# A change to a kernel

A Trainium2 kernel in raw Bass. Each change is traced through the code before it is run; then its result is given, and at the end why.

## The inputs

From the reference program:

~~~python
kernel_name = 'mk_xattn_ffn_d1_seqx_r4_ae4b90'
~~~

The reference program's inputs, by name, type and shape:

~~~text
x: float32 [4, 512, 512]
ctx_512: float32 [4, 512, 128]
L0_xattn_W0: float32 [8, 128, 64]
L0_xattn_a_self0: float32 [8, 64]
L0_xattn_a_neigh0: float32 [8, 64]
L0_xattn_b0: float32 [8, 64]
L0_xattn_W1: float32 [8, 512, 64]
L0_xattn_a_self1: float32 [8, 64]
L0_xattn_a_neigh1: float32 [8, 64]
L0_xattn_b1: float32 [8, 64]
L0_ffn_W1: float32 [2048, 512]
L0_ffn_W2: float32 [512, 2048]
~~~

## The kernel

This version passes the check below. Parts that the changes do not touch are left out, as marked.

~~~python
import concourse.bass as bass
from concourse import mybir
from contextlib import ExitStack
FP32 = mybir.dt.float32
FP16 = mybir.dt.float16
BF16 = mybir.dt.bfloat16
ALU = mybir.AluOpType
ACT = mybir.ActivationFunctionType
AX = mybir.AxisListType
P = 128
G, N, F_IN = 4, 512, 128
H, F_OUT = 8, 64
D = H * F_OUT
FF = 2048
RT = N // P
NT = G * RT
KD = D // P
KF = FF // P
FC = FF // D
HK = KF // 2
# ... lines 21 to 25 left out
ROUND16 = 1536.0
class Chain:
    def __init__(self, eng, sem, base=0):
        self.eng, self.sem, self.base, self.n = eng, sem, base, 0
# ... lines 30 to 32 left out
    def add(self, ins):
        self.n += 1
        ins.then_inc(self.sem, 1)
def general_attention(nc, A, x2, ident, sb, pb, sem):
# ... lines 37 to 40 left out
    hT = sb("gp_hT", [P, KD, N], FP32)
    W = [sb("gp_gat_w0", [P, 1, D], FP32), sb("gp_gat_w1", [P, KD, D], FP32)]
# ... lines 43 to 69 left out
    const_in, x_in, t_out, t_in = sem("g_const_in"), sem("g_x_in"), sem("g_t_out"), sem("g_t_in")
    chain, v_ready, var_ready, rstd_ready, mask_ready = (sem(s) for s in (
        "g_chain", "g_v_ready", "g_var_ready", "g_rstd_ready", "g_mask_ready"))
# ... lines 73 to 80 left out
    with nc.Block() as block:
# ... lines 82 to 106 left out
        def _(pe):
# ... lines 108 to 110 left out
            with pe.Fori(0, G) as g:
                pe.wait_ge(x_in, 32 * g + 32)
                for l in range(2):
                    XT = ctxT if l == 0 else hT
# ... lines 115 to 274 left out
def feed_forward(nc, A, x2, wq, wdeq, ident16, sb, pb, sem):
# ... lines 276 to 292 left out
    hid = sb("gp_hidden", [P, 2, FF], FP32)
    ham = sb("gp_h_absmax", [P, 2, 4], FP32)
# ... lines 295 to 298 left out
    ps_1 = [pb(f"gp_ps_1_{i}", [P, D], FP32) for i in range(2)]
    ps_h = [pb(f"gp_ps_h_{i}", [P, HK * P], FP16) for i in range(2)]
    ps_2 = pb("gp_ps_2", [P, D], FP32)
    half_set, chain, xvar, xrstd, xq, xdq_ready = (sem(s) for s in (
        "f_half_set", "f_chain", "f_xvar", "f_xrstd", "f_xq", "f_xdq"))
    xT, xqT_ready, f1, silu, hq, hT, hqT_a, hqT_b, f2, outr = (sem(s) for s in (
        "f_xT", "f_xqT", "f_f1", "f_silu", "f_hq", "f_hT", "f_hqT_a", "f_hqT_b", "f_f2", "f_out"))
    stored = [sem(f"f_stored{i}") for i in range(2)]
    with nc.Block() as block:
# ... lines 308 to 323 left out
        def _(pe):
# ... lines 325 to 336 left out
            def hidden(n, j, first=False):
                pe.wait_ge(xqT_ready, n + 1)
                for c in range(FC):
                    if not (first and c < 2):
                        pe.wait_ge(silu, FC * n + c - 1)
                    for kc in range(KD):
                        last = nc.tensor.matmul(ps_1[c % 2][:], xqT[:, j, kc, :], w1q[:, kc, c * D:(c + 1) * D],
                                                start=(kc == 0), stop=(kc == KD - 1))
                    last.then_inc(f1, 1)
            def project(n, j, first=False):
# ... lines 347 to 349 left out
                for c in range(HK):
                    last = nc.tensor.transpose(ps_h[0][:, c * P:(c + 1) * P], h16[:, j, c * P:(c + 1) * P], ident16[:])
# ... lines 352 to 354 left out
                for c in range(HK):
                    last = nc.tensor.transpose(ps_h[1][:, c * P:(c + 1) * P],
# ... lines 357 to 361 left out
                for kc in range(KF):
                    if kc == HK:
                        pe.wait_ge(hqT_b, n + 1)
                    last = nc.tensor.matmul(ps_2[:], hqT[:, j, kc, :], w2q[:, kc, :],
# ... lines 366 to 388 left out
        def _(act):
# ... lines 390 to 404 left out
            def copy_hT(n, j):
                act.wait_ge(hT, 2 * n + 1)
                if not (isinstance(n, int) and n < 2):
                    act.wait_ge(f2, n - 1)
                nc.scalar.activation(hqT[:, j, 0:HK].rearrange("p c n -> p (c n)"), ps_h[0][:], ACT.Copy,
                                     bias=-ROUND16).then_inc(hqT_a, 1)
# ... lines 411 to 431 left out
        def _(dve):
            def dequant_x():
                nc.vector.tensor_scalar(xdq[:], xan[:], wdeq[:, 0:1], None, ALU.mult).then_inc(xdq_ready, 1)
            PER_X, PER_T = RT * 4 + 1 + 4, 4
            def prepare_x(g, link):
# ... lines 437 to 449 left out
                for t in range(RT):
                    link.add(nc.vector.tensor_reduce(xam[:, t:t + 1], xc[:, t, :], AX.X, ALU.max,
                                                     apply_absolute_value=True))
# ... lines 453 to 461 left out
                for t in range(RT):
                    qv = q16[:, g % 2, t, :] if isinstance(g, int) else \
                        q16[:, bass.ds(g % 2, 1), t, :].rearrange("p o d -> p (o d)")
                    last = nc.vector.tensor_scalar(qv, xc[:, t, :], xA[:, t:t + 1], ROUND16, ALU.mult, ALU.add)
                last.then_inc(xq, 1)
            def round_h(n, j, link, first=False):
                dve.wait_ge(silu, FC * (n + 1))
                link(nc.vector.tensor_reduce(ham[:, j, 0:1], hid[:, j, :], AX.X, ALU.max, apply_absolute_value=True))
                link(nc.vector.tensor_scalar(ham[:, j, 1:2], ham[:, j, 0:1], QMIN_SCALE, 1.0 / QMAX, ALU.max, ALU.mult))
                link(nc.vector.reciprocal(ham[:, j, 2:3], ham[:, j, 1:2]))
                link(nc.vector.tensor_scalar(ham[:, j, 3:4], ham[:, j, 1:2], wdeq[:, 1:2], None, ALU.mult))
                if not first:
                    dve.wait_ge(hT, 2 * (n - 1))
                nc.vector.tensor_scalar(h16[:, j, :], hid[:, j, :], ham[:, j, 2:3], ROUND16,
                                        ALU.mult, ALU.add).then_inc(hq, 1)
            def copy_hT(n, j, first=False):
                dve.wait_ge(hT, 2 * n + 2)
                if not first:
                    dve.wait_ge(f2, n - 1)
                nc.vector.tensor_scalar(hqT[:, j, HK:KF].rearrange("p c n -> p (c n)"), ps_h[1][:], -ROUND16, None,
                                        ALU.add).then_inc(hqT_b, 1)
            def result(n, j, first=False):
                dve.wait_ge(f2, n + 1)
                if not first:
                    dve.wait_ge(stored[j], 8 * (n - j))
                xv = x2[:, n, :] if isinstance(n, int) else x2[:, bass.ds(n, 1), :].rearrange("p o d -> p (o d)")
                nc.vector.scalar_tensor_tensor(out=res[:, j, :], in0=ps_2[:], scalar=ham[:, j, 3:4], in1=xv,
                                               op0=ALU.mult, op1=ALU.add).then_inc(outr, 1)
# ... lines 490 to 501 left out
            per_g, base = RT * PER_T + PER_X, link.n
# ... lines 503 to 521 left out
def wait(eng, sem, value):
    if not isinstance(value, int) or value > 0:
        eng.wait_ge(sem, value)
# ... lines 525 to 528 left out
def one_neighbour(nc, A, wq, wdeq, ident, ident16, verdict, sb, pb, sem):
    NS = 6
    PC = FF
    X = sb("x_all", [P, NT, D], FP32)
    raw = sb("w_raw", [P, NS, PC], FP32)
    slot = [[0, 1, 2, 3], [4, 5, 0, 1]]
    w16 = sb("w_rounded", [P, 2, PC], FP16)
# ... lines 536 to 538 left out
    ones = sb("ones", [P, P], FP32)
    w0 = sb("w0", [P, D], FP32)
    w1 = sb("w1", [P, KD, D], FP32)
    b0T = sb("b0T", [P, KD], FP32)
# ... lines 543 to 547 left out
    idx = sb("idx", [P, NT, 1], mybir.dt.uint32)
    idx2 = sb("idx2", [P, NT, 1], mybir.dt.uint32)
    cg = sb("ctx_gathered", [P, RT, F_IN], FP32)
    yT = sb("yT", [P, N], FP32)
    E = sb("elu_exp", [P, 2, D], FP32)
    hT = sb("hT", [P, KD, N], FP32)
    gb = sb("gat_out", [P, 2, D], FP32)
    junk = sb("squares", [P, D], FP32)
# ... lines 556 to 566 left out
    nhalf = sb("neg_half", [P, 2], FP32)
    phalf = sb("half", [P, 64], FP32)
    rest = sb("wait_carrier", [P, 1], FP32)
# ... lines 570 to 575 stand in the diff
    b1h = h16[0:96, 0, 0:2 * D].bitcast(BF16).rearrange("p (k d) -> p k d", k=2)
    hqT = sb("hqT", [P, 2, KF, P], BF16)
    res = sb("result", [P, 2, D], FP32)
    norms = sb("norms", [P, 10], FP32)
    rown = sb("ctx_norms", [P, NT], FP32)
# ... lines 581 to 586 stand in the diff
    slack = sb("slack", [P, 1], FP32)
    a_row, b0_row = raw[0:1, 4, :], raw[0:1, 5, 0:D]
    ps_x = pb("ps_x", [P, D], FP16)
    ps_1 = [pb(f"ps_1_{i}", [P, D], FP32) for i in range(2)]
    ps_h = [pb(f"ps_h_{i}", [P, HK * P], FP16) for i in range(2)]
    ps_2 = pb("ps_2", [P, D], FP32)
    ps_g = [pb(f"ps_g{i}", [P, D], FP32) for i in range(2)]
    idx_dram = nc.dram_tensor("idx_scratch", [NT * P, 1], mybir.dt.uint32)
    idx_v = idx_dram.ap().rearrange("(g p t) o -> p g (t o)", g=G, t=RT)
    ctx_rows = A["ctx"].rearrange("g n f -> (g n) f")
    x_v = A["x"].rearrange("g (p t) d -> p g (t d)", t=RT)
    out_v = A["out"].rearrange("g (p t) d -> p g (t d)", t=RT)
    ff_v = [A["ff1"].rearrange("(c p) f -> p c f", p=P), A["ff2"].rearrange("(c p) d -> p c d", p=P)]
# ... lines 600 to 616 stand in the diff
            def load_x(g):
                sp.dma_start(X[:, g * RT:(g + 1) * RT, :].rearrange("p t d -> p (t d)"), x_v[:, g, :]).then_inc(x_in[g], 16)
            def load_piece(i, c):
                dst, src = raw[:, slot[i][c], :], ff_v[i]
                n = KD if i == 0 else KF
                src = src[:, c * n // KD:(c + 1) * n // KD, :].rearrange("p c f -> p (c f)") if i == 0 else \
                    src[:, c * n // KD:(c + 1) * n // KD, :]
                if i:
                    dst = dst.rearrange("p (c f) -> p c f", f=D)
                sp.dma_start(dst, src).then_inc(ff_in[i][c], 16)
            load_x(0)
            sp.dma_start(w0[:], A["w0"]).then_inc(w0_in, 16)
# ... lines 629 to 644 stand in the diff
            sp.wait_ge(rounded, KD + 2)
            sp.dma_start(a_row, A["a_flat"]).then_inc(row_in, 16)
            sp.dma_start(b0_row, A["b0row"]).then_inc(row_in, 16)
            with sp.Fori(0, G) as g:
                for t in range(RT):
                    j = t % 2
                    sp.wait_ge(outr, RT * g + t + 1)
                    sp.dma_start(out_v[:, bass.ds(g, 1), t * D:(t + 1) * D], res[:, j:j + 1, :]).then_inc(stored[j], 16)
            for j in range(2):
                sp.wait_ge(stored[j], 16 * (NT // 2))
        @block.gpsimd
        def _(pool):
            for n, i in enumerate((ident, ident16)):
                nc.gpsimd.memset(i[:], 0.0).then_inc(id_set, 1)
                pool.wait_ge(id_set, 2 * n + 1)
# ... lines 660 to 681 stand in the diff
            def add_x(n, j):
                pool.wait_ge(g1_done, n + 1)
                x = at(X, n)
                nc.gpsimd.tensor_tensor(x, x, gb[:, j, :], ALU.add).then_inc(x2_done, 1)
            def root(m):
                pool.wait_ge(xvar, m + 1)
                nc.gpsimd.tensor_tensor(xrs[:], xve[:], nhalf[:], ALU.pow).then_inc(xrstd, 1)
            second_places(0)
# ... lines 690 to 705 stand in the diff
            nc.gpsimd.tensor_tensor(rms[:], rms[:], phalf[:, 0:NT], ALU.pow).then_inc(pow2_out, 1)
        @block.tensor
        def _(pe):
# ... lines 709 to 725 stand in the diff
                    if t == 0:
                        pe.wait_ge(h0_done, KD * (g + 1))
                    if t >= 2:
                        pe.wait_ge(g1_done, RT * g + t - 1)
                    ps = ps_g[(t + 1) % 2]
                    nc.tensor.matmul(ps[:], sel[:], b1p[:], start=True, stop=False)
                    for c in range(KD):
                        last = nc.tensor.matmul(ps[:], hT[:, c, t * P:(t + 1) * P], w1[:, c, :],
                                                start=False, stop=(c == KD - 1))
                    last.then_inc(g1_mm, 1)
            def transpose_x(n, i):
                if i % 2 == 0:
                    pe.wait_ge(xq, n // 2 + 1 if isinstance(n, int) else (n - i) // 2 + i // 2 + 1)
                wait(pe, xqT_ready, n)
                for c in range(KD):
                    last = nc.tensor.transpose(ps_x[:, c * P:(c + 1) * P],
                                               q16[:, i // 2, i % 2, c * P:(c + 1) * P], ident16[:])
                last.then_inc(xT, 1)
            w1q = wq[0][:].rearrange("p (c f) -> p c f", c=KD)
# ... lines 745 to 750 stand in the diff
                        last = nc.tensor.matmul(ps_1[c % 2][:], xqT[:, j, kc, :], w1q[:, kc, c * D:(c + 1) * D],
                                                start=(kc == 0), stop=(kc == KD - 1))
                    last.then_inc(f1, 1)
            def transpose_h(n, j):
                pe.wait_ge(hq, n + 1)
                for b, copied in enumerate((hqT_a, hqT_b)):
                    wait(pe, copied, n)
                    for c in range(HK):
                        k = b * HK + c
# ... lines 760 to 813 stand in the diff
                act.wait_ge(ff_in[i][c], 16)
                wait(act, asq_done, KD * i + c)
                nc.scalar.activation(hid[:, 1, :], raw[:, slot[i][c], :], ACT.Abs,
                                     accum_out=wsums[:, i, c:c + 1]).then_inc(asq_done, 1)
            def round_piece(i, c):
                n = KD * i + c
# ... lines 820 to 832 stand in the diff
                    nc.scalar.activation(E[:, (t + 1) % 2, :], ps_g[(t + 1) % 2][:], ACT.Exp).then_inc(e1, 1)
            def squares(g):
                act.wait_ge(x_in[g], 16)
                for t in range(RT):
                    n = RT * g + t
                    wait(act, sq_done, n)
                    nc.scalar.activation(junk[:], X[:, n, :], ACT.Square,
                                         accum_out=sumsq[:, n:n + 1]).then_inc(sq_done, 1)
            def copy_xT(n, j):
                act.wait_ge(xT, n + 1)
                wait(act, f1, FC * (n - 1))
                nc.scalar.activation(xqT[:, j].rearrange("p c n -> p (c n)"), ps_x[:], ACT.Copy,
                                     bias=-ROUND16).then_inc(xqT_ready, 1)
            def silus(n, i):
                if i % 2 == 0:
                    act.wait_ge(xdq_ready, (n - i) // 2 + i // 2 + 1)
                wait(act, hq, n - 1)
                for c in range(FC):
                    act.wait_ge(f1, FC * n + c + 1)
                    nc.scalar.activation(hid[:, i % 2, c * D:(c + 1) * D], ps_1[c % 2][:], ACT.Silu,
                                         scale=xdq[:, i // 2, i % 2:i % 2 + 1]).then_inc(silu, 1)
            def copy_hT(n, j):
                act.wait_ge(hTt, 2 * n + 1)
# ... lines 856 to 905 stand in the diff
                link(nc.vector.max(top[:, n, :], X[:, n, :]))
                link(nc.vector.max_index(place[:, n % 2, :], top[:, n, :], X[:, n, :]))
                nc.vector.tensor_scalar(idx[:, n, :], place[:, n % 2, 0:1], float(N - 1), float(n // RT * N),
                                        ALU.min, ALU.add).then_inc(idx_ready, 1)
            def split_b1():
                dve.wait_ge(b_in, 32)
                link(nc.vector.memset(sel[:], 0.0))
                for k in range(3):
                    last = nc.vector.memset(sel[32 * k:32 * k + 1, :], 1.0)
                last.then_inc(sel_set, 1)
# ... lines 916 to 922 left out
            def weight_scale(i):
                dve.wait_ge(asq_done, KD * (i + 1))
                nc.vector.tensor_reduce(wsum[:, i:i + 1], wsums[:, i, :], AX.X, ALU.add).then_inc(summed, 2)
                dve.wait_ge(wtotal, i + 1)
# ... lines 927 to 945 stand in the diff
                    n = RT * g + t
                    k = (t + 1) % 2
                    dve.wait_ge(e1, n + 1)
                    link(nc.vector.tensor_scalar(E[:, k, :], E[:, k, :], 1.0, -1.0, ALU.min, ALU.add))
                    wait(dve, x2_done, n - 1)
                    nc.vector.tensor_tensor(gb[:, t % 2, :], ps_g[k][:], E[:, k, :], ALU.max).then_inc(g1_done, 1)
            def statistics(g, q):
                dve.wait_ge(x2_done, RT * g + 2 * q + 2)
                for t in range(2):
                    link.add(nc.vector.bn_stats(xst[:, t, :], at(X, RT * g + 2 * q + t)))
                dve.wait_ge(chain, link.base + link.n)
# ... lines 957 to 959 left out
                dve.wait_ge(chain, link.base + link.n)
# ... lines 961 to 964 left out
                dve.wait_ge(chain, link.base + link.n)
                link(nc.vector.tensor_reduce(xam[:], xc[:], AX.X, ALU.max, apply_absolute_value=True))
            def round_x(g, q):
                dve.wait_ge(xrstd, 2 * g + q + 1)
                link(nc.vector.tensor_tensor(xan[:], xam[:], xrs[:], ALU.mult))
                link(nc.vector.tensor_scalar(xan[:], xan[:], QMIN_SCALE, 1.0 / QMAX, ALU.max, ALU.mult))
                link(nc.vector.reciprocal(xiv[:], xan[:]))
                link(nc.vector.tensor_tensor(xA[:], xiv[:], xrs[:], ALU.mult))
                wait(dve, silu, FC * (RT * (g - 1) + 2 * q + 2))
                nc.vector.tensor_scalar(xdq[:, q, :], xan[:], wdeq[:, 0:1], None, ALU.mult).then_inc(xdq_ready, 1)
                for t in range(2):
                    last = nc.vector.tensor_scalar(q16[:, q, t, :], xc[:, t, :], xA[:, t:t + 1], ROUND16,
# ... lines 977 to 987 stand in the diff
            def copy_hT(n, j):
                dve.wait_ge(hTt, 2 * n + 2)
                wait(dve, f2, n - 1)
# ... lines 991 to 1026 stand in the diff
                dve.wait_ge(n_mm, 1)
                link.add(nc.vector.memset(sq0[:, 10:16], 0.0))
                link.add(nc.vector.memset(sq0[:, 48:64], 0.0))
                link.add(nc.vector.tensor_reduce(sq0[:, 0:1], ps_g[1][0:1, 0:P], AX.X, ALU.max))
                link(nc.vector.tensor_copy(sq0[:, 2:10], ps_g[0][0:1, 1:9]))
                link.add(nc.vector.tensor_copy(sq0[:, 10:11], ps_g[0][0:1, 0:1]))
                link(nc.vector.tensor_scalar(rms[:], sumsq[:], 1.0 / N, EPS, ALU.mult, ALU.add))
                dve.sem_inc(pow_in, 1)
                dve.sem_inc(pow2_in, 1)
            def bound_rest():
# ... lines 1037 to 1049 left out
            def row_slack():
# ... lines 1051 to 1055 left out
                link(nc.vector.tensor_scalar(far[:, 0, :], far[:, 0, :], 2.0 ** -19, None, ALU.mult))
                link(nc.vector.scalar_tensor_tensor(out=far[:, 0, :], in0=rms[:], scalar=bnd[:], in1=far[:, 0, :],
                                                    op0=ALU.mult, op1=ALU.add))
                link(nc.vector.tensor_tensor(far[:, 1, :], top[:, :, 0], top[:, :, 1], ALU.subtract))
                link(nc.vector.tensor_tensor(far[:, 1, :], far[:, 1, :], far[:, 0, :], ALU.subtract))
                nc.vector.tensor_reduce(slack[:], far[:, 1, :], AX.X, ALU.min).then_inc(v_in, 1)
            link = Chain(dve, chain)
            link.add(nc.vector.memset(ones[:], 1.0))
            dve.wait_ge(chain, link.n)
            dve.sem_inc(ones_set, 1)
            dve.wait_ge(x_in[0], 16)
# ... lines 1067 to 1107 stand in the diff
        def scope(c):
            return (lambda n, s, d: c.enter_context(nc.sbuf_tensor(n, s, d)),
                    lambda n, s, d: c.enter_context(nc.psum_tensor(n, s, d)),
                    lambda n: c.enter_context(nc.semaphore(n)))
        sb, pb, sem = scope(ctx)
        ident = sb("ident", [P, P], FP32)
        ident16 = sb("ident16", [P, P], FP16)
        verdict = sb("verdict", [1, 1], mybir.dt.int32)
        wq = [sb("w1q", [P, KD * FF], BF16), sb("w2q", [P, KF * D], BF16)]
        wdeq = sb("w_dequant", [P, 2], FP32)
# ... lines 1118 to 1154 left out
~~~

## The check

Each version is built for the chip and then run in the instruction-level simulator with its race detector on. The run must end, and the outputs must be finite and agree with the reference within bounds. A version can fail by a data race, a semaphore race, a deadlock, NaN or inf, wrong values, a read of memory that it has not written, or a refusal by the build. The simulator fills memory that was never written with NaN and refuses most reads of bytes that still belong to an earlier tile.

## Change 1, to the kernel above

~~~diff
--- before.py
+++ after.py
@@ -570,6 +570,7 @@
     q16 = sb("x_rounded", [P, 2, 2, D], FP16)
     xqT = sb("xqT", [P, 2, KD, P], BF16)
     hid = sb("hidden", [P, 2, FF], FP32)
+    hmx = sb("h_chunk_max", [P, FC], FP32)
     ham = sb("h_absmax", [P, 2, 4], FP32)
     h16 = sb("h_rounded", [P, 2, FF], FP16)
     b1r = hid[0:96, 0, 0:2 * D].rearrange("p (k d) -> p k d", k=2)
@@ -581,6 +582,7 @@
     sq0 = sb("squared_row", [1, 64], FP32)
     rt0 = sb("root_row", [1, 64], FP32)
     small = sb("small", [1, 16], FP32)
+    warm = sb("warm", [1, 2], FP32)
     bnd = sb("bound", [P, 1], FP32)
     rms = sb("rms", [P, NT], FP32)
     far = sb("far", [P, 2, NT], FP32)
@@ -600,17 +602,24 @@
     names = ("id_set ones_set sel_set half_set chain summed wtotal scaled rounded clipped wq_done idx_ready "
              "b1_ready yT_mm yT_cp h0_mm e0 h0_done g1_mm e1 g1_done sq_done x2_done xvar xrstd xq xdq_ready "
              "xT xqT_ready f1 silu hq hTt hqT_a hqT_b f2 outr asq_done norm_sq norm_ready n_mm pow_in pow_out "
-             "c_ready c_mm v_in v_mm verdict_ready pow2_in pow2_out").split()
+             "c_ready warmed c_mm v_in v_mm verdict_ready pow2_in pow2_out").split()
     S = {n: sem("s_" + n) for n in names}
     (id_set, ones_set, sel_set, half_set, chain, summed, wtotal, scaled, rounded, clipped, wq_done, idx_ready,
      b1_ready, yT_mm, yT_cp, h0_mm, e0, h0_done, g1_mm, e1, g1_done, sq_done, x2_done, xvar, xrstd, xq, xdq_ready,
      xT, xqT_ready, f1, silu, hq, hTt, hqT_a, hqT_b, f2, outr, asq_done, norm_sq, norm_ready, n_mm, pow_in, pow_out,
-     c_ready, c_mm, v_in, v_mm, verdict_ready, pow2_in, pow2_out) = (S[n] for n in names)
+     c_ready, warmed, c_mm, v_in, v_mm, verdict_ready, pow2_in, pow2_out) = (S[n] for n in names)
     x_in = [sem(f"s_x_in{g}") for g in range(G)]
     ff_in = [[sem(f"s_ff_in{i}_{c}") for c in range(KD)] for i in range(2)]
     w0_in, w1_in, b_in, ctx_in, row_in = (sem(f"s_{n}") for n in ("w0_in", "w1_in", "b_in", "ctx_in", "row_in"))
-    idx_out, idx2_in, cg_in = (sem(f"s_{n}") for n in ("idx_out", "idx2_in", "cg_in"))
+    idx_out, cg_in = [sem("s_idx_out0"), sem("s_idx_out")], sem("s_cg_in")
+    idx2_in = [sem(f"s_idx2_in{t}") for t in range(RT)]
     stored = [sem(f"s_stored{i}") for i in range(2)]
+    def store_places(eng, g):
+        eng.dma_start(idx_v[:, g, :], idx[:, g * RT:(g + 1) * RT, :].rearrange("p t o -> p (t o)")).then_inc(idx_out[min(g, 1)], 16)
+    def first_banks(g):
+        if isinstance(g, int) and g < 2:
+            return ps_1[0], [ps_g[1], ps_1[1], ps_g[0], ps_1[0]]
+        return ps_g[0], [ps_g[1], ps_g[0], ps_g[1], ps_g[0]]
     with nc.Block() as block:
         @block.sync
         def _(sp):
@@ -629,16 +638,20 @@
             sp.dma_start(b0T[:], A["b0T"]).then_inc(b_in, 16)
             sp.dma_start(b1[:], A["b"][1].partition_broadcast(96)).then_inc(b_in, 16)
             load_x(1)
+            sp.wait_ge(x_in[0], 16)
             sp.dma_start(w1[:], A["w1"].rearrange("(c p) d -> p c d", p=P)).then_inc(w1_in, 16)
-            for c in range(KD):
-                load_piece(0, c)
+            sp.wait_ge(w1_in, 16)
             load_x(2)
-            for c in range(2):
-                load_piece(1, c)
+            sp.wait_ge(x_in[2], 16)
             load_x(3)
-            for c in range(2, KD):
-                sp.wait_ge(rounded, c - 1)
-                load_piece(1, c)
+            sp.wait_ge(x_in[3], 16)
+            pieces = [(i, c) for i in range(2) for c in range(KD)]
+            for n, (i, c) in enumerate(pieces):
+                if n >= 2:
+                    sp.wait_ge(ff_in[pieces[n - 2][0]][pieces[n - 2][1]], 16)
+                if (i, c) >= (1, 2):
+                    sp.wait_ge(rounded, c - 1)
+                load_piece(i, c)
             sp.wait_ge(rounded, 3)
             sp.dma_start(raw[:, 2, :].rearrange("p (t f) -> p t f", f=F_IN),
                          A["ctx"].rearrange("g (t p) f -> p (g t) f", p=P)).then_inc(ctx_in, 16)
@@ -660,22 +673,25 @@
                 nc.gpsimd.affine_select(out=i[:], in_=i[:], compare_op=ALU.not_equal, fill=1.0, base=0,
                                         pattern=[[-1, P]], channel_multiplier=1).then_inc(id_set, 1)
             nc.gpsimd.memset(nhalf[:], -0.5)
+            nc.gpsimd.memset(warm[:], 0.0).then_inc(id_set, 1)
             nc.gpsimd.memset(phalf[:], 0.5).then_inc(half_set, 1)
             pool.wait_ge(half_set, 1)
             def second_places(g):
-                pool.wait_ge(idx_ready, RT * (g + 1))
-                pool.dma_start(idx_v[:, g, :], idx[:, g * RT:(g + 1) * RT, :].rearrange("p t o -> p (t o)")
-                               ).then_inc(idx_out, 16)
-                pool.wait_ge(idx_out, 16 * (g + 1))
+                if g:
+                    pool.wait_ge(idx_ready, RT * (g + 1))
+                    store_places(pool, g)
+                    pool.wait_ge(idx_out[1], 16 * g)
+                else:
+                    pool.wait_ge(idx_out[0], 16)
                 for t in range(RT):
                     n = RT * g + t
                     nc.gpsimd.indirect_dma_start(
                         out=idx2[:, n, :], out_offset=None, in_=idx_dram.ap(),
-                        in_offset=bass.IndirectOffsetOnAxis(ap=idx[:, n, :], axis=0)).then_inc(idx2_in, 16)
+                        in_offset=bass.IndirectOffsetOnAxis(ap=idx[:, n, :], axis=0)).then_inc(idx2_in[t], 16)
             def gather(g):
-                pool.wait_ge(idx2_in, 16 * RT * (g + 1))
                 wait(pool, yT_mm, g)
                 for t in range(RT):
+                    pool.wait_ge(idx2_in[t], 16 * (g + 1))
                     nc.gpsimd.indirect_dma_start(
                         out=cg[:, t, :], out_offset=None, in_=ctx_rows,
                         in_offset=bass.IndirectOffsetOnAxis(ap=idx2[:, RT * g + t, :], axis=0)).then_inc(cg_in, 16)
@@ -690,16 +706,21 @@
             gather(0)
             second_places(1)
             gather(1)
-            for g in range(G):
+            for n in range(2 * RT):
+                add_x(n, n % 2)
+                if n in (RT - 1, RT + 1):
+                    root((n - RT) // 2 + 1)
+            second_places(2)
+            gather(2)
+            second_places(3)
+            root(2)
+            root(3)
+            gather(3)
+            for g in range(2, G):
                 for t in range(RT):
                     add_x(RT * g + t, t % 2)
-                    if t % 2:
-                        root(2 * g + t // 2)
-                if g == 0:
-                    second_places(2)
-                    second_places(3)
-                if g + 2 < G:
-                    gather(g + 2)
+                    if t >= 2:
+                        root(2 * g + t - 2)
             pool.wait_ge(pow_in, 1)
             nc.gpsimd.tensor_tensor(rt0[:], sq0[:], phalf[0:1, :], ALU.pow).then_inc(pow_out, 1)
             pool.wait_ge(pow2_in, 1)
@@ -709,17 +730,23 @@
             def weight_total(i):
                 pe.wait_ge(summed, 2 * i + 2)
                 nc.tensor.matmul(ps_2[:, i:i + 1], ones[:], wsum[:, i:i + 1], start=True, stop=True).then_inc(wtotal, 1)
-            def gat_first(g):
-                wait(pe, g1_done, RT * g)
+            def gat_transpose(g):
+                if not (isinstance(g, int) and g < 2):
+                    pe.wait_ge(g1_done, RT * g)
                 pe.wait_ge(cg_in, 16 * RT * (g + 1))
                 for t in range(RT):
-                    last = nc.tensor.transpose(ps_g[0][:, t * P:(t + 1) * P], cg[:, t, :], ident[:])
+                    last = nc.tensor.transpose(first_banks(g)[0][:, t * P:(t + 1) * P], cg[:, t, :], ident[:])
                 last.then_inc(yT_mm, 1)
-                pe.wait_ge(yT_cp, g + 1)
-                for c in range(KD):
-                    if c >= 2:
+            def gat_first(g, pieces=range(KD)):
+                early = isinstance(g, int) and g < 2
+                for c in pieces:
+                    if c == 0:
+                        pe.wait_ge(yT_cp, g + 1)
+                    if early and c in (0, 2):
+                        wait(pe, g1_done, RT * g - 1 + c // 2)
+                    if not early and c >= 2:
                         pe.wait_ge(h0_done, KD * g + c - 1)
-                    nc.tensor.matmul(ps_g[(c + 1) % 2][:], w0[:, c * P:(c + 1) * P], yT[:],
+                    nc.tensor.matmul(first_banks(g)[1][c][:], w0[:, c * P:(c + 1) * P], yT[:],
                                      start=True, stop=True).then_inc(h0_mm, 1)
             def gat_second(g, tiles):
                 for t in tiles:
@@ -745,6 +772,8 @@
             w2q = wq[1][:].rearrange("p (c d) -> p c d", c=KF)
             def hidden(n, j):
                 pe.wait_ge(xqT_ready, n + 1)
+                if isinstance(n, int) and n == 0:
+                    pe.wait_ge(h0_done, KD * 2)
                 for c in range(FC):
                     wait(pe, silu, FC * n + c - 1)
                     for kc in range(KD):
@@ -760,54 +789,77 @@
                         last = nc.tensor.transpose(ps_h[b][:, c * P:(c + 1) * P], h16[:, j, k * P:(k + 1) * P],
                                                    ident16[:])
                     last.then_inc(hTt, 1)
-            def project(n, j):
-                wait(pe, outr, n)
-                pe.wait_ge(hqT_a, n + 1)
-                for kc in range(KF):
-                    if kc == HK:
-                        pe.wait_ge(hqT_b, n + 1)
+            def project(n, j, part):
+                if part == 0:
+                    wait(pe, outr, n)
+                pe.wait_ge((hqT_a, hqT_b)[part], n + 1)
+                for kc in range(part * HK, (part + 1) * HK):
                     last = nc.tensor.matmul(ps_2[:], hqT[:, j, kc, :], w2q[:, kc, :],
                                             start=(kc == 0), stop=(kc == KF - 1))
-                last.then_inc(f2, 1)
-            def body(g, final=False):
+                if part == 1:
+                    last.then_inc(f2, 1)
+            def body(g, gat=True, final=False):
                 for i in range(RT):
                     n = RT * g + i
+                    transpose_h(n, i % 2)
                     if not (final and i == RT - 1):
                         hidden(n + 1, (i + 1) % 2)
-                    if not final and i < 2:
-                        if i == 0:
-                            gat_first(g + 1)
-                        gat_second(g + 1, (2 * i, 2 * i + 1))
-                    transpose_h(n, i % 2)
+                    if gat and i == 0:
+                        gat_transpose(g + 1)
+                    project(n, i % 2, 0)
+                    if gat and i == 0:
+                        gat_first(g + 1, (0, 1))
+                    if final and i == RT - 1:
+                        slack_row()
+                    project(n, i % 2, 1)
+                    if gat and i == 0:
+                        gat_first(g + 1, (2, 3))
+                    if gat and i in (1, 2):
+                        gat_second(g + 1, (2 * i - 2,))
                     if not (final and i >= 2):
                         transpose_x(n + 2, (i + 2) % RT)
-                    project(n, i % 2)
+                    if gat and i in (1, 2):
+                        gat_second(g + 1, (2 * i - 1,))
+                    if final and i == 1:
+                        norm_sums()
+                    if final and i == 2:
+                        spread_bound()
+            def norm_sums():
+                pe.wait_ge(norm_ready, 1)
+                nc.tensor.matmul(ps_g[0][0:1, 0:9], ones[:, 0:1], norms[:, 1:10], start=True, stop=True)
+                nc.tensor.transpose(ps_g[1][0:1, 0:P], norms[:, 0:1], ident[:]).then_inc(n_mm, 1)
+            def spread_bound():
+                pe.wait_ge(c_ready, 1)
+                nc.tensor.matmul(ps_g[0][:, 16:17], ones[0:1, :], small[0:1, 8:9], start=True, stop=True).then_inc(c_mm, 1)
+            def slack_row():
+                pe.wait_ge(v_in, 1)
+                nc.tensor.transpose(ps_g[1][0:1, 0:P], slack[:], ident[:]).then_inc(v_mm, 1)
             pe.wait_ge(id_set, 4)
             pe.wait_ge(ones_set, 1)
             pe.wait_ge(w0_in, 16)
+            gat_transpose(0)
             gat_first(0)
             pe.wait_ge(w1_in, 16)
             pe.wait_ge(sel_set, 1)
             pe.wait_ge(b1_ready, 1)
-            gat_second(0, range(RT))
+            gat_second(0, (0, 1, 2))
+            gat_transpose(1)
+            gat_second(0, (3,))
+            gat_first(1)
+            gat_second(1, (0,))
             weight_total(0)
+            gat_second(1, (1, 2))
             transpose_x(0, 0)
+            gat_second(1, (3,))
             transpose_x(1, 1)
             pe.wait_ge(wq_done, KD)
             hidden(0, 0)
             weight_total(1)
             pe.wait_ge(scaled, 2)
-            body(0)
+            body(0, gat=False)
             with pe.Fori(1, G - 1) as g:
                 body(g)
-            pe.wait_ge(norm_ready, 1)
-            nc.tensor.matmul(ps_g[0][0:1, 0:9], ones[:, 0:1], norms[:, 1:10], start=True, stop=True)
-            nc.tensor.transpose(ps_g[1][0:1, 0:P], norms[:, 0:1], ident[:]).then_inc(n_mm, 1)
-            pe.wait_ge(c_ready, 1)
-            nc.tensor.matmul(ps_g[0][:, 16:17], ones[0:1, :], small[0:1, 8:9], start=True, stop=True).then_inc(c_mm, 1)
-            body(G - 1, final=True)
-            pe.wait_ge(v_in, 1)
-            nc.tensor.transpose(ps_g[1][0:1, 0:P], slack[:], ident[:]).then_inc(v_mm, 1)
+            body(G - 1, gat=False, final=True)
         @block.scalar
         def _(act):
             def sum_piece(i, c):
@@ -820,13 +872,22 @@
                 wait(act, wq_done, n - 1)
                 nc.scalar.activation(w16[:, c % 2, :], raw[:, slot[i][c], :], ACT.Copy, scale=wscale[:, i:i + 1],
                                      bias=ROUND16).then_inc(rounded, 1)
+            def copy_yT(g):
+                act.wait_ge(yT_mm, g + 1)
+                wait(act, h0_mm, KD * g)
+                nc.scalar.copy(yT[:], first_banks(g)[0][:]).then_inc(yT_cp, 1)
             def gat_first(g):
-                act.wait_ge(yT_mm, g + 1)
-                nc.scalar.copy(yT[:], ps_g[0][:]).then_inc(yT_cp, 1)
                 for c in range(KD):
                     act.wait_ge(h0_mm, KD * g + c + 1)
-                    nc.scalar.activation(E[:, (c + 1) % 2, :], ps_g[(c + 1) % 2][:], ACT.Exp,
+                    if isinstance(g, int) and g < 2:
+                        if c >= 2:
+                            act.wait_ge(h0_done, KD * g + c - 1)
+                        else:
+                            wait(act, g1_done, RT * g - 1 + c if g else 0)
+                    nc.scalar.activation(E[:, (c + 1) % 2, :], first_banks(g)[1][c][:], ACT.Exp,
                                          bias=b0T[:, c:c + 1]).then_inc(e0, 1)
+            def warm_silu():
+                nc.scalar.activation(warm[0:1, 1:2], warm[0:1, 0:1], ACT.Silu).then_inc(warmed, 1)
             def gat_second(g, tiles):
                 for t in tiles:
                     act.wait_ge(g1_mm, RT * g + t + 1)
@@ -856,50 +917,76 @@
                 wait(act, f2, n - 1)
                 nc.scalar.activation(hqT[:, j, 0:HK].rearrange("p c n -> p (c n)"), ps_h[0][:], ACT.Copy,
                                      bias=-ROUND16).then_inc(hqT_a, 1)
-            def body(g, final=False):
+            def body(g, gat=True, final=False, between=()):
                 for i in range(RT):
                     n = RT * g + i
+                    copy_hT(n, i % 2)
                     if not (final and i == RT - 1):
                         silus(n + 1, (i + 1) % RT)
-                    if not final and i < 2:
-                        if i == 0:
-                            gat_first(g + 1)
-                        gat_second(g + 1, (2 * i, 2 * i + 1))
-                    copy_hT(n, i % 2)
+                    if gat and i == 0:
+                        copy_yT(g + 1)
+                        gat_first(g + 1)
+                    if gat and i in (1, 2):
+                        gat_second(g + 1, (2 * i - 2,))
                     if not (final and i >= 2):
                         copy_xT(n + 2, i % 2)
+                    if gat and i in (1, 2):
+                        gat_second(g + 1, (2 * i - 1,))
+                    if gat and i < 3:
+                        act.wait_ge(warmed, 3 * (g - 1) + i + 1)
+                        warm_silu()
+                    if i < len(between):
+                        between[i]()
+            def square_ctx():
+                act.wait_ge(ctx_in, 16)
+                nc.scalar.activation(raw[:, 3, :], raw[:, 2, :], ACT.Square).then_inc(norm_sq, 1)
+                nc.scalar.activation(junk[:], w0[:], ACT.Square, accum_out=norms[:, 1:2]).then_inc(norm_sq, 1)
+                nc.scalar.activation(raw[:, 0, :], w1[:].rearrange("p c d -> p (c d)"), ACT.Square).then_inc(norm_sq, 1)
+            def square_rows():
+                act.wait_ge(row_in, 32)
+                nc.scalar.activation(raw[0:1, 1, :], a_row, ACT.Square).then_inc(norm_sq, 1)
+                act.wait_ge(norm_sq, 4)
+                nc.scalar.activation(junk[0:1, :], b0_row, ACT.Square, accum_out=sq0[:, 1:2]).then_inc(norm_sq, 1)
+            act.wait_ge(id_set, 5)
+            warm_silu()
+            squares(0)
+            act.wait_ge(idx_ready, RT)
+            store_places(act, 0)
+            squares(1)
+            squares(2)
+            squares(3)
             act.wait_ge(b_in, 32)
-            squares(0)
+            copy_yT(0)
             gat_first(0)
             for t in range(RT):
+                gat_second(0, (t,))
+                if t == 2:
+                    copy_yT(1)
                 sum_piece(0, t)
-                gat_second(0, (t,))
+            gat_first(1)
+            gat_second(1, (0,))
             act.wait_ge(scaled, 1)
-            for c in range(KD):
-                round_piece(0, c)
-            squares(1)
+            round_piece(0, 0)
+            gat_second(1, (1,))
+            round_piece(0, 1)
+            gat_second(1, (2,))
             copy_xT(0, 0)
+            round_piece(0, 2)
+            gat_second(1, (3,))
             copy_xT(1, 1)
+            round_piece(0, 3)
+            for c in range(2):
+                sum_piece(1, c)
             silus(0, 0)
-            for c in range(KD):
+            for c in range(2, KD):
                 sum_piece(1, c)
             act.wait_ge(scaled, 2)
             for c in range(KD):
                 round_piece(1, c)
-            squares(2)
-            squares(3)
-            body(0)
-            act.wait_ge(ctx_in, 16)
-            nc.scalar.activation(raw[:, 3, :], raw[:, 2, :], ACT.Square).then_inc(norm_sq, 1)
-            nc.scalar.activation(junk[:], w0[:], ACT.Square, accum_out=norms[:, 1:2]).then_inc(norm_sq, 1)
-            nc.scalar.activation(raw[:, 0, :], w1[:].rearrange("p c d -> p (c d)"), ACT.Square).then_inc(norm_sq, 1)
-            act.wait_ge(row_in, 32)
-            nc.scalar.activation(raw[0:1, 1, :], a_row, ACT.Square).then_inc(norm_sq, 1)
-            act.wait_ge(norm_sq, 4)
-            nc.scalar.activation(junk[0:1, :], b0_row, ACT.Square, accum_out=sq0[:, 1:2]).then_inc(norm_sq, 1)
+            body(0, gat=False)
             with act.Fori(1, G - 1) as g:
                 body(g)
-            body(G - 1, final=True)
+            body(G - 1, gat=False, final=True, between=(square_ctx, square_rows))
         @block.vector
         def _(dve):
             def index(n):
@@ -927,19 +1014,19 @@
                 link(nc.vector.tensor_scalar(wdeq[:, i:i + 1], ps_2[:, i:i + 1], 1.0 / (D * FF), QMIN_SCALE,
                                              ALU.mult, ALU.max))
                 nc.vector.reciprocal(wscale[:, i:i + 1], wdeq[:, i:i + 1]).then_inc(scaled, 1)
-            def clip_pieces(i):
-                for c in range(KD):
-                    dve.wait_ge(rounded, KD * i + c + 1)
-                    link(nc.vector.tensor_scalar(w16[:, c % 2, :], w16[:, c % 2, :], ROUND16 - 1, ROUND16 + 1,
-                                                 ALU.max, ALU.min))
-                    nc.vector.tensor_scalar(wq[i][:, c * PC:(c + 1) * PC], w16[:, c % 2, :], -ROUND16, None,
-                                            ALU.add).then_inc(wq_done, 1)
+            def clip_piece(i, c):
+                dve.wait_ge(rounded, KD * i + c + 1)
+                link(nc.vector.tensor_scalar(w16[:, c % 2, :], w16[:, c % 2, :], ROUND16 - 1, ROUND16 + 1,
+                                             ALU.max, ALU.min))
+                nc.vector.tensor_scalar(wq[i][:, c * PC:(c + 1) * PC], w16[:, c % 2, :], -ROUND16, None,
+                                        ALU.add).then_inc(wq_done, 1)
             def gat_first(g):
                 for c in range(KD):
                     k = (c + 1) % 2
+                    ps = first_banks(g)[1][c]
                     dve.wait_ge(e0, KD * g + c + 1)
                     link(nc.vector.tensor_scalar(E[:, k, :], E[:, k, :], 1.0, -1.0, ALU.min, ALU.add))
-                    nc.vector.scalar_tensor_tensor(out=hT[:, c, :], in0=ps_g[k][:], scalar=b0T[:, c:c + 1],
+                    nc.vector.scalar_tensor_tensor(out=hT[:, c, :], in0=ps[:], scalar=b0T[:, c:c + 1],
                                                    in1=E[:, k, :], op0=ALU.add, op1=ALU.max).then_inc(h0_done, 1)
             def gat_second(g, tiles):
                 for t in tiles:
@@ -977,11 +1064,14 @@
                                                    ALU.mult, ALU.add)
                 last.then_inc(xq, 1)
             def round_h(n, j):
-                dve.wait_ge(silu, FC * (n + 1))
-                link(nc.vector.tensor_reduce(ham[:, j, 0:1], hid[:, j, :], AX.X, ALU.max, apply_absolute_value=True))
+                for c in range(FC):
+                    dve.wait_ge(silu, FC * n + c + 1)
+                    link.add(nc.vector.tensor_reduce(hmx[:, c:c + 1], hid[:, j, c * D:(c + 1) * D], AX.X, ALU.max,
+                                                     apply_absolute_value=True))
+                dve.wait_ge(chain, link.base + link.n)
+                link(nc.vector.tensor_reduce(ham[:, j, 0:1], hmx[:], AX.X, ALU.max))
                 link(nc.vector.tensor_scalar(ham[:, j, 1:2], ham[:, j, 0:1], QMIN_SCALE, 1.0 / QMAX, ALU.max, ALU.mult))
                 link(nc.vector.reciprocal(ham[:, j, 2:3], ham[:, j, 1:2]))
-                link.add(nc.vector.tensor_scalar(ham[:, j, 3:4], ham[:, j, 1:2], wdeq[:, 1:2], None, ALU.mult))
                 wait(dve, hTt, 2 * (n - 1))
                 nc.vector.tensor_scalar(h16[:, j, :], hid[:, j, :], ham[:, j, 2:3], ROUND16,
                                         ALU.mult, ALU.add).then_inc(hq, 1)
@@ -991,36 +1081,43 @@
                 nc.vector.tensor_scalar(hqT[:, j, HK:KF].rearrange("p c n -> p (c n)"), ps_h[1][:], -ROUND16, None,
                                         ALU.add).then_inc(hqT_b, 1)
             def result(n, j):
-                dve.wait_ge(chain, link.base + link.n)
+                link(nc.vector.tensor_scalar(ham[:, j, 3:4], ham[:, j, 1:2], wdeq[:, 1:2], None, ALU.mult))
                 dve.wait_ge(f2, n + 1)
                 wait(dve, stored[j], 8 * (n - j))
                 nc.vector.scalar_tensor_tensor(out=res[:, j, :], in0=ps_2[:], scalar=ham[:, j, 3:4], in1=at(X, n),
                                                op0=ALU.mult, op1=ALU.add).then_inc(outr, 1)
-            def body(g, final=False, between=()):
-                between = list(between)
+            def body(g, gat=True, final=False, between=()):
                 for i in range(RT):
                     n = RT * g + i
-                    round_h(n, i % 2)
                     if not (isinstance(n, int) and n == 0):
                         result(n - 1, (i - 1) % 2)
-                    if not final:
-                        if i == 0:
-                            gat_first(g + 1)
-                        if i < 2:
-                            gat_second(g + 1, (2 * i, 2 * i + 1))
-                        if i in (1, 2):
-                            statistics(g + 1, i - 1)
                     copy_hT(n, i % 2)
-                    if not final and i in (1, 2):
-                        round_x(g + 1, i - 1)
-                    if between:
-                        between.pop(0)()
+                    if i == 0:
+                        round_x(g, 1)
+                    if not (final and i == RT - 1):
+                        round_h(n + 1, (i + 1) % 2)
+                    if gat and i == 0:
+                        gat_first(g + 1)
+                    if not final and i == 2:
+                        statistics(g + 1, 0)
+                    if gat and i in (1, 2):
+                        gat_second(g + 1, (2 * i - 2,))
+                    if not final and i == 2:
+                        round_x(g + 1, 0)
+                    if gat and i in (1, 2):
+                        gat_second(g + 1, (2 * i - 1,))
+                    if not final and i == 3:
+                        statistics(g + 1, 1)
+                    if i < len(between):
+                        between[i]()
             def norm_squares():
-                dve.wait_ge(norm_sq, 5)
+                dve.wait_ge(norm_sq, 3)
                 link(nc.vector.tensor_reduce(rown[:], raw[:, 3, :].rearrange("p (t f) -> p t f", f=F_IN), AX.X, ALU.add))
                 link.add(nc.vector.tensor_reduce(norms[:, 0:1], rown[:], AX.X, ALU.max))
                 link.add(nc.vector.tensor_reduce(norms[:, 2:10], raw[:, 0, :].rearrange("p (c h o) -> p h c o", c=KD, o=F_OUT),
                                                  AX.XY, ALU.add))
+            def row_squares():
+                dve.wait_ge(norm_sq, 5)
                 link(nc.vector.tensor_reduce(sq0[:, 16:48], raw[0:1, 1, :].rearrange("p (a o) -> p a o", o=F_OUT), AX.X, ALU.add))
                 dve.sem_inc(norm_ready, 1)
             def bound():
@@ -1067,41 +1164,49 @@
             for t in range(RT):
                 index(t)
             split_b1()
-            dve.wait_ge(x_in[1], 16)
-            for t in range(RT):
-                index(RT + t)
+            for g in (1, 2):
+                dve.wait_ge(x_in[g], 16)
+                for t in range(RT):
+                    index(RT * g + t)
             dve.wait_ge(w0_in, 16)
             gat_first(0)
-            gat_second(0, (0, 1))
-            gat_second(0, (2, 3))
+            dve.wait_ge(x_in[3], 16)
+            for t in range(RT):
+                gat_second(0, (t,))
+                index(RT * 3 + t)
+            gat_first(1)
             weight_scale(0)
             statistics(0, 0)
+            gat_second(1, (0,))
             round_x(0, 0)
+            clip_piece(0, 0)
+            gat_second(1, (1,))
+            clip_piece(0, 1)
+            gat_second(1, (2,))
             statistics(0, 1)
-            round_x(0, 1)
-            clip_pieces(0)
-            for g in range(2, G):
-                dve.wait_ge(x_in[g], 16)
-                for t in range(RT):
-                    index(RT * g + t)
+            clip_piece(0, 2)
+            gat_second(1, (3,))
+            clip_piece(0, 3)
+            round_h(0, 0)
             weight_scale(1)
-            clip_pieces(1)
-            body(0)
-            norm_squares()
+            for c in range(KD):
+                clip_piece(1, c)
+            body(0, gat=False)
             base = link.n
-            per_g = RT * 4 + KD + RT + 2 * (2 + 1 + 2 + 2 + 1) + 2 * 4
+            per_g = RT * (FC + 4) + KD + RT + 2 * (2 + 1 + 2 + 2 + 1) + 2 * 4
             with dve.Fori(1, G - 1) as g:
                 link = Chain(dve, chain, base + (g - 1) * per_g)
                 body(g)
                 assert link.n == per_g, (link.n, per_g)
             link = Chain(dve, chain, base + (G - 2) * per_g)
-            bound()
-            bound_rest()
-            body(G - 1, final=True, between=[row_slack])
-            result(NT - 1, (NT - 1) % 2)
+            def bounds():
+                bound()
+                bound_rest()
+            body(G - 1, gat=False, final=True, between=(norm_squares, row_squares, bounds, row_slack))
             dve.wait_ge(v_mm, 1)
             link(nc.vector.tensor_reduce(small[:, 9:10], ps_g[1][0:1, 0:P], AX.X, ALU.min))
             nc.vector.tensor_scalar(verdict[:], small[:, 9:10], 0.0, None, ALU.is_gt).then_inc(verdict_ready, 1)
+            result(NT - 1, (NT - 1) % 2)
             dve.wait_ge(verdict_ready, 1)
 def attention_and_feed_forward(nc, A):
     with ExitStack() as ctx:
~~~

### Trace

1. The diff in order.
 - New `hmx` [P,4] and `warm` [1,2]; new semaphore `warmed`; `idx_out` becomes two semaphores, `idx2_in` becomes four; helpers `store_places` and `first_banks` (ps_1 lent to groups 0 and 1).
 - SP: loads throttled.
 - Pool: `warm` memset on `id_set`, group 0 store moved to ACT, gathers and roots reordered.
 - PE: `gat_transpose` split off, `hidden` waits `h0_done`, `project` in two parts, tail matmuls inside the final body.
 - ACT: `copy_yT`, `warm_silu`, squares first, pieces interleaved.
 - DVE: chunked maxima, `ham[...,3:4]` moved to `result`, `round_h` one tile ahead, `round_x(g,1)` in the next body, new `per_g`.

2. Setup. Does the fifth `id_set` increment upset `pe.wait_ge(id_set, 4)`? All five come from Pool in queue order, and the wait for 3 precedes the second select, so 4 means that select. ACT waits 5 before `warm_silu`, so `warm[0:1,0:1]` holds 0. `warmed`: 1 after the prologue; at g=1, i=0..2 waits 1, 2, 3; at g=2 waits 4, 5, 6. Each equals the count so far. Closed.

3. Places. ACT waits `idx_ready` 4, stores, and Pool waits `idx_out[0]` 16. Later stores wait `idx_out[1]` 16, 32, 48, one in flight each. Can a store meet an indirect read of the scratch? `gather(g)` waits `idx2_in[t]` 16(g+1) for all t before the next `second_places`, so no. `cg` is rewritten after `yT_mm` g. The Trainium skill's DMA page wants the full count per in-flight slot; four semaphores give that.

4. SP. Piece (1,2) goes to slot 0 after `rounded` 1, (1,3) to slot 1 after 2. The x and w1 loads need no engine, so the added waits on them end.

5. Borrowed banks. Group 0: transposes in ps_1[0], then ps_g[1], ps_1[1], ps_g[0], ps_1[0]; the last follows `yT_cp` 1. Group 1 transposes overwrite ps_1[0] after `gat_second(0)` waited `h0_done` 4. `gat_first(1)`: c=0 waits `g1_done` 3 (t=2 used ps_g[1]), c=2 waits 4 (t=3 used ps_g[0]). ACT waits 3 and 4 for E[1] and E[0], then `h0_done` 5 and 6. `copy_yT(1)` waits `h0_mm` 4. DVE rewrites hT after `e1` 4, hence after `g1_mm` 4. `hidden(0)` takes ps_1 after `h0_done` 8. Eight banks remain in total.

6. Prologue cycles. ACT `copy_yT(1)` sits before `gat_second(0,3)`; PE also puts `gat_transpose(1)` before t=3, and Pool reaches `gather(1)` with only `yT_mm` 1. DVE `weight_scale(0)` needs `asq_done` 4, which ACT gives after t=3; PE's `weight_total(0)` follows `gat_second(1,(0,))`, which needs `h0_done` 8 from before. DVE `round_x(0,0)` needs root(0), placed after add_x(3), whose `g1_done` 4 exists. `clip_piece(0,0)` needs `rounded` 1, issued on ACT before t=1 of group 1. PE t=3 of group 1 needs `g1_done` 6; DVE's t=1 comes after that clip. root(1) after add_x(5) meets `xvar` 2. `round_h(0,0)` needs `silu` 4, on ACT before sum_piece(1,2). No cycle.

7. Does project(0) read w2q too early? `round_h(0,0)` now stands before `clip_piece(1, c)`, so `hq` 1 no longer implies the clips. Part 0 waits `hqT_a` 1; ACT's copy follows `round_piece(1,3)`, whose wait is `wq_done` 6. kc 0..7 read columns 0..4095, which are pieces (1,0) and (1,1), counts 5 and 6. Part 1 waits `hqT_b` 1, issued by DVE after all clips; the skill gives the VectorE queue as strict FIFO. Exactly covered.

8. DVE bookkeeping. `round_h`: 4 adds plus 3 links; `result`: 1. So RT*(FC+4) matches; gat_first 4, gat_second 4, statistics 2*8, round_x 2*4 are unchanged, so `per_g` agrees. `hmx` is read after the chain wait. `ham[j,3:4]` for n-1 is formed in `result(n-1)`, before `round_h(n+1)` overwrites the same j. wdeq[:,1:2] is ready by then. `h16` waits `hTt` 2(n-1), `hid` waits `hq` n-1: both fit depth two. At n=1, `round_h` writes h16[1], fresh.

9. Steady body, g=1. PE i=0: transpose_h(4) on `hq` 5 from the previous body; hidden(5) on `xqT_ready` 6 from the previous copy_xT; gat_transpose(2) on `g1_done` 8; part 0 on `outr` 4 from result(3), DVE's first act. c=2 waits `h0_done` 9, which DVE gives after round_h(5), whose silus ACT already ran. transpose_x(6) needs round_x(1,1), in DVE i=0. Pool gather(3) needs `yT_mm` 3, then add_x(8). i=2: statistics(2,0) needs `x2_done` 10, from t=0,1 at i=1; round_x(2,0) needs root(4) after add_x(10), whose `g1_done` 11 is just done. i=3 needs `x2_done` 12. Before that, roots 2 and 3 match body(0). At g=2 the same holds, with gather(3) complete already.

10. Interleaved matmuls between project halves use ps_g, not ps_2's bank, so the zero region stated in the skill's PSUM page does not reach the open group.

11. Final body. i=0: ACT gives `norm_sq` 3, DVE waits 3. i=1: square_rows gives 5, row_squares gives `norm_ready`; PE norm_sums stands after project(13) and transpose_x(15), so ACT and DVE reach their parts. i=2: bounds waits `n_mm`, then pow; PE spread_bound is after project(14), and result(14) comes later. i=3: row_slack needs copy_hT(15), from transpose_h(15); slack_row then runs inside project(15), and result(15) follows the verdict. ps_g reuse follows DVE signals. The bodies of bound_rest and row_slack are partly left out.

12. Space: 16 + 8 bytes per partition before any padding, five semaphores; growth is small.

13. Weighing: no fault was found. The riskiest access is the w2q read in project(0), closed by `wait(act, wq_done, n - 1)` at n=7 and by `hqT_b`. The forecast is a pass, with residual risk in the left-out lines and in the many reorderings.

Verdict before the run: it passes the check (chance of passing: 86 in 100).

### Result

The version passed the check.

## Why change 1 passed

A near version deadlocked:

~~~text
DeadlockException: Deadlock detected!
simulate(): machine quiescent with 17 timeline(s) still parked — deadlock:
  core 0 I-1636: parked on SemWait { wait: SyncWait { sync_type: semaphore, id: 127, ant_name: Some("s_xT"), wait_mode: sem_ge_reg, wait_value: None, wait_reg: Some("Activation_tmp_1633") }, receive_overhead_ns: 4 }
  core 0 I-2477: parked on SemWait { wait: SyncWait { sync_type: semaphore, id: 124, ant_name: Some("s_xrstd"), wait_mode: sem_ge_reg, wait_value: None, wait_reg: Some("DVE_tmp_2474") }, receive_overhead_ns: 7 }
[cut]
~~~

From that version to this one:

~~~diff
--- before.py
+++ after.py
@@ -714,12 +714,12 @@
             gather(2)
             second_places(3)
-            for g in range(1, G):
-                for q in range(2):
-                    root(2 * g + q)
-                if g == 1:
-                    gather(3)
-                if g + 1 < G:
-                    for t in range(RT):
-                        add_x(RT * (g + 1) + t, t % 2)
+            root(2)
+            root(3)
+            gather(3)
+            for g in range(2, G):
+                for t in range(RT):
+                    add_x(RT * g + t, t % 2)
+                    if t >= 2:
+                        root(2 * g + t - 2)
             pool.wait_ge(pow_in, 1)
             nc.gpsimd.tensor_tensor(rt0[:], sq0[:], phalf[0:1, :], ALU.pow).then_inc(pow_out, 1)
~~~

The fragile place is the Pool order around `root(4)` in the steady body at g=1. In DVE's i=2 the order is `statistics(2,0)`, tile t=2 (`g1_done` 11), `round_x(2,0)`, then tile t=3 (`g1_done` 12). `round_x(2,0)` waits `dve.wait_ge(xrstd, 2 * g + q + 1)`, that is 5, which only `root(4)` supplies.

In this version Pool runs `add_x(10)`, which waits `g1_done` 11, and then `root(2 * g + t - 2)` with g=2, t=2, which is `root(4)`; only afterwards comes `add_x(11)` with its wait for 12. DVE is released and goes on to t=3.

The near version ran `add_x` for all four tiles 8 to 11 before `root(4)`. `add_x(11)` waits `g1_done` 12, DVE gives 12 only after `round_x(2,0)`, and that waits for `root(4)`: a cycle on every schedule. The message fits: DVE is parked on `s_xrstd`. Activation, parked on `s_xT`, is likely at `copy_xT(8)`, whose transpose needs `xq` 5 from the same `round_x(2,0)`; the cut message prints no register values.

The deciding rule comes from the code: each queue waits in order, so a producer may not stand behind a wait that its consumer satisfies only after it has taken the producer's result.

On a chip. No chip run of this version is shown, and a pass in the simulator leaves that open.

The trace in hindsight. The forecast was right. Step 9 decided it: "round_x(2,0) needs root(4) after add_x(10), whose g1_done 11 is just done" is the very ordering that the near version broke, and its counts (`x2_done` 10 and 12, `g1_done` 11) recount correctly. The increments of `xvar` inside `statistics`, used in steps 6 and 9, stand on left-out lines, as do the whole body of `bound_rest` and the first part of `row_slack` in step 11. The result settles, for the simulator, the reordering doubts that step 13 left open. The riskiest access named, `w2q` in `project`, is truly closed.

To carry over. When tiles of two engines are interleaved more finely, check for each in-order queue that a result its consumer awaits (`root(4)`) is not placed behind a wait (`g1_done` 12) that the same consumer satisfies only later.
